# A change to a kernel

A Trainium2 kernel in raw Bass. Each change is traced through the code before it is run; then its result is given, and at the end why.

## The inputs

From the reference program:

~~~python
kernel_name = 'mk_gnn_preln_d1_gnn_r32_ac0c36'
~~~

The reference program's inputs, by name, type and shape:

~~~text
x: float32 [50000, 128]
src: int32 [50000]
dst: int32 [50000]
edge_attr_128: float32 [50000, 128]
L0_gnn_W1: float32 [256, 128]
L0_gnn_b1: float32 [128]
L0_gnn_W2: float32 [128, 128]
L0_gnn_b2: float32 [128]
L0_gnn_W3: float32 [128, 128]
L0_gnn_b3: float32 [128]
L0_gnn_ln_gamma: float32 [128]
L0_gnn_ln_beta: float32 [128]
~~~

## The kernel

This version passes the check below. Parts that the changes do not touch are left out, as marked.

~~~python
from contextlib import ExitStack
import concourse.bass as bass
from concourse import mybir
P = 128
ALU = mybir.AluOpType
ACT = mybir.ActivationFunctionType
AX_X = mybir.AxisListType.X
F32 = mybir.dt.float32
BF16 = mybir.dt.bfloat16
I32 = mybir.dt.int32
F32R = mybir.dt.float32r
ROWS = 4
GROUP = P * ROWS
WIN_QUADS = (22, 22, 22, 22, 20, 20)
WINS = len(WIN_QUADS)
WIDE = WIN_QUADS.count(WIN_QUADS[0])
QUADS = max(WIN_QUADS)
WIN_COLS = ROWS * QUADS
BLOCK = 4
EPS = 1e-5
UNROLL = 8
ACT_ROWS = 2
X_BUFS = 4
EDGE_BUFS = 4
OUT_BUFS = 4
PAIR = 2
KEEP = 8
LOOP_FROM = 6
LOAD_X_AHEAD = 5
LOAD_E_AHEAD = 4
GEN_COLS = 10
GEN_EDGE_BUFS = 4
class Turn:
    def __init__(self, g, phase=None, whole=None, general=False):
        self.g, self.phase, self.whole, self.general = g, phase, whole, general
    def ring(self, n):
        return 0 if self.general else self.phase % n
    def round(self, n):
        if self.general:
            return self.g
        return self.whole * (UNROLL // n) + self.phase // n
    def depth(self, n):
        return 1 if self.general else n
def wait_count(eng, sem, value):
    if isinstance(value, int) and value <= 0:
        return
    eng.wait_ge(sem, value)
def gnn_layer(nc, x, dst, edge, w1_dram, b1, w2, b2, w3, b3, gamma, beta, out):
    N, D = x.shape
    E = edge.shape[0]
    assert D == P and N % ROWS == 0 and E % BLOCK == 0
    GROUPS = -(-N // GROUP)
    LAST = GROUPS - 1
    LAST_BASE = N - GROUP
    LAST_SKIP = (LAST * GROUP - LAST_BASE) // ROWS
    DST_PARTS = 125
    RUN = E // DST_PARTS
    RUN_BLOCKS = RUN // BLOCK
    assert E % DST_PARTS == 0 and RUN % BLOCK == 0 and GROUPS <= P
    assert N <= 1 << 16 and RUN_BLOCKS <= P
    LAST_BLOCK = (E - P) // BLOCK
    SPAN = P // BLOCK
    assert sum(WIN_QUADS) == P and len(set(WIN_QUADS[WIDE:])) == 1 and (E - P) % BLOCK == 0
    FULL_BOUNDS = LAST * WINS
    LAST_FIRST = FULL_BOUNDS + 1
    BOUNDS = LAST_FIRST + WINS + 1
    WINDOWS = BOUNDS - 1
    TILES = -(-WINDOWS // P)
    TILE_ROWS = [min(P, WINDOWS - P * k) for k in range(TILES)]
    EARLY_TILES = 2
    EARLY = EARLY_TILES * P
    LATE = BOUNDS - EARLY
    assert EARLY < FULL_BOUNDS and max(EARLY, LATE) <= 512
    GEN_BATCHES = RUN // GEN_COLS
    assert RUN % GEN_COLS == 0 and GEN_BATCHES % GEN_EDGE_BUFS == 0
    LOOP_TURNS = (LAST - LOAD_X_AHEAD - LOOP_FROM) // UNROLL * UNROLL
    LOOP_TO = LOOP_FROM + LOOP_TURNS
    x_rows = x.rearrange("(q r) f -> q (r f)", r=ROWS)
    dst_runs = dst.rearrange("(q j) -> q j", j=RUN)
    edge_runs = edge.rearrange("(q j) f -> q (j f)", j=RUN)
    dst_flat = dst.rearrange("(e o) -> e o", o=1)
    with ExitStack() as ctx:
        def sb(name, shape, dt=F32):
            return ctx.enter_context(nc.sbuf_tensor(name, shape, dt))
        def ps(name, shape=(P, GROUP), dt=F32):
            return ctx.enter_context(nc.psum_tensor(name, list(shape), dt))
        def sem(name):
            return ctx.enter_context(nc.semaphore(name))
        w1 = sb("w1", [P, 2, P])
# ... lines 90 to 117 left out
        block_hi = sb("block_hi", [DST_PARTS, RUN_BLOCKS], BF16)
        block_lo = sb("block_lo", [DST_PARTS, RUN_BLOCKS], BF16)
        past_first = sb("past_first", [DST_PARTS, BOUNDS], BF16)
        run_pick = sb("run_pick", [DST_PARTS, BOUNDS], BF16)
# ... lines 122 to 129 left out
        faults_any = sb("faults_any", [1, 1])
# ... lines 131 to 163 left out
        h2_ps = ps("h2_ps")
        y_ps = [ps(f"y_ps{i}") for i in range(PAIR)]
# ... lines 166 to 174 left out
        s_ix = sem("index_steps")
# ... lines 176 to 208 left out
        s_biased = sem("y_ps_holds_b3")
        s_yps = sem("y_ps_ready")
        s_sq = sem("sum_sq_ready")
        s_std2 = sem("std2_ready")
        s_rstd2 = sem("rstd2_ready")
        s_scaled = sem("scaled_ready")
        s_out = sem("out_ready")
        s_ge = [sem(f"gen_edges_loaded{i}") for i in range(GEN_EDGE_BUFS)]
        s_ghot = sem("gen_hot_ready")
        s_gmm = sem("gen_batches_summed")
        s_grel = sem("gen_rel_steps")
        WEIGHT_LOADS = 9
        def all_turns(eng, turn):
            for i in range(-LOAD_E_AHEAD, LOOP_FROM):
                turn(lambda ahead, i=i: Turn(i + ahead, i + ahead, 0))
            with eng.Fori(0, LOOP_TURNS // UNROLL) as j:
                first = eng.snap(j * UNROLL)
                for u in range(UNROLL):
                    phase = LOOP_FROM + u
                    turn(lambda ahead, u=u, phase=phase: Turn(first + (phase + ahead), phase + ahead, j))
            for i in range(LOOP_TO, GROUPS + 4):
                turn(lambda ahead, i=i: Turn(i + ahead, i + ahead, 0))
        def there(t):
            return not isinstance(t.g, int) or 0 <= t.g < GROUPS
        def is_first(t):
            return isinstance(t.g, int) and t.g == 0
        def is_preloaded(t):
            return isinstance(t.g, int) and t.g < (1 if t.general else X_BUFS)
        def is_last(t):
            return isinstance(t.g, int) and t.g == LAST
        def kept(t):
            slot = t.g % KEEP if isinstance(t.g, int) else t.g & (KEEP - 1)
            if t.general:
                slot = 0
            return x_keep[:, bass.ds(slot, 1), :].rearrange("p o (r f) -> p (o r) f", r=ROWS)
        def add_kept(eng, t):
            eng.wait_ge(s_scaled, t.g + 1)
            eng.wait_ge(s_keep, t.g + 1)
            r = result[:, t.ring(OUT_BUFS), :, :]
            eng.tensor_tensor(r, r, kept(t), ALU.add).then_inc(s_out, 1)
        def store_result(eng, t, signal):
            skip = LAST_SKIP if is_last(t) else 0
            node = LAST_BASE + skip * ROWS if is_last(t) else t.g * GROUP
            eng.dma_start(out[bass.ds(node, GROUP - skip * ROWS), :].rearrange("(p r) f -> p (r f)", r=ROWS),
                          result[skip:P, t.ring(OUT_BUFS), :, :].rearrange("p r f -> p (r f)")) \
                .then_inc(signal, 16)
        def two_paths(eng, fast, general):
            eng.wait_ge(s_ix, IX_DONE)
            flag = eng.value_load(bad_i[0:1, 0:1], min_val=0, max_val=2 * P)
            with eng.If(flag < 1):
                fast()
            with eng.Else():
                general()
        def general_turns(eng, turn):
            turn(Turn(0, general=True))
            with eng.Fori(1, LAST) as g:
                turn(Turn(g, general=True))
            turn(Turn(LAST, general=True))
        IX_CLEAR = 1
        IX_PICK = (5, 7)
        IX_PAST = (8, 13)
        IX_ROWS = (10, 17)
        IX_STARTS = (12, 23)
        IX_FAULTS = 18
        IX_DONE = 20
        PREPARED = 2
        PARTS = (slice(0, EARLY), slice(EARLY, BOUNDS))
        TILE_PARTS = (range(0, EARLY_TILES), range(EARLY_TILES, TILES))
        block = ctx.enter_context(nc.Block())
        @block.sync
        def _(sp):
            sp.dma_start(dst_i[:, :], dst_runs).then_inc(s_dst, 16)
            with nc.allow_non_contiguous_dma("one first dst of each run"):
                sp.dma_start(next_i[0:DST_PARTS - 1, :], dst_runs[1:DST_PARTS, 0:1]).then_inc(s_next, 16)
            for tile, src in ((w1[:, 0, :], w1_dram[0:P, :]), (w1[:, 1, :], w1_dram[P:2 * P, :]),
                              (w2s[:, :], w2), (w3s[:, :], w3)):
                sp.dma_start(tile, src).then_inc(s_weights, 16)
            with nc.allow_non_contiguous_dma("a bias is a column"):
                for tile, src in ((b1c, b1), (b2c, b2)):
                    sp.dma_start(tile[:, :], src.rearrange("(p o) -> p o", o=1)).then_inc(s_weights, 16)
            for tile, src in ((b3_all, b3), (gamma_all, gamma), (beta_all, beta)):
                sp.dma_start(tile[:, :], bass.AP(src.tensor, 0, [[0, P], [1, P]])).then_inc(s_weights, 16)
            def is_hoisted(t):
                return isinstance(t.g, int) and t.g < EDGE_BUFS
            def load_windows(t):
                first = t.g * WINS
                _, starts = nc.values_load_multi_w_load_instructions(
                    start_i[0:1, bass.ds(first, WINS)], engines=[sp.engine],
                    min_val=0, max_val=E - P, skip_runtime_bounds_check_because="the index stage keeps starts within 0 and E - P")
                for w in range(WINS):
                    sp.dma_start(edges[:, t.ring(EDGE_BUFS), w, :], edge[bass.ds(starts[w], P), :]) \
                        .then_inc(s_e[t.ring(EDGE_BUFS)], 16)
            def load_edges(t):
                if not there(t) or is_hoisted(t):
                    return
                wait_count(sp, s_aggps, t.g - EDGE_BUFS + 1)
                load_windows(t)
            sp.wait_ge(s_ix, IX_STARTS[0])
            for g in range(EDGE_BUFS):
                load_windows(Turn(g, g, 0))
            def fast():
                def turn(at):
                    load_edges(at(LOAD_E_AHEAD))
                    if is_last(at(-2)):
                        sp.wait_ge(s_out, LAST + 1)
                        store_result(sp, at(-2), s_last_stored)
                        sp.wait_ge(s_last_stored, 16)
                sp.wait_ge(s_ix, IX_STARTS[1])
                all_turns(sp, turn)
            def general():
                for b in range(EDGE_BUFS):
                    sp.wait_ge(s_e[b], 16 * WINS)
                def turn(t):
                    with sp.Fori(0, GEN_BATCHES // GEN_EDGE_BUFS) as k:
                        for b in range(GEN_EDGE_BUFS):
                            sp.wait_ge(s_gmm, t.g * GEN_BATCHES + k * GEN_EDGE_BUFS + (b + 1))
                            sp.dma_start(gen_edges[:, b, :, :].rearrange("p c f -> p (c f)"),
                                         edge_runs[:, bass.ds((k * GEN_EDGE_BUFS + b) * GEN_COLS * P, GEN_COLS * P)]) \
                                .then_inc(s_ge[b], 16)
                general_turns(sp, turn)
            two_paths(sp, fast, general)
        @block.gpsimd
        def _(pool):
            groups = bound_row[:, 0:FULL_BOUNDS].rearrange("p (g w) -> p g w", w=WINS)
            wide, narrow = ROWS * WIN_QUADS[0], ROWS * WIN_QUADS[-1]
            pool.iota(groups[:, :, 0:WIDE], [[GROUP, LAST], [wide, WIDE]], base=0,
                      channel_multiplier=0, allow_small_or_imprecise_dtypes=True)
            pool.iota(groups[:, :, WIDE:WINS], [[GROUP, LAST], [narrow, WINS - WIDE]], base=WIDE * wide,
                      channel_multiplier=0, allow_small_or_imprecise_dtypes=True)
            pool.iota(bound_row[:, FULL_BOUNDS:LAST_FIRST], [[0, 1]], base=LAST * GROUP,
                      channel_multiplier=0, allow_small_or_imprecise_dtypes=True)
            pool.iota(bound_row[:, LAST_FIRST:LAST_FIRST + WIDE], [[wide, WIDE]], base=LAST_BASE,
                      channel_multiplier=0, allow_small_or_imprecise_dtypes=True)
            pool.iota(bound_row[:, LAST_FIRST + WIDE:BOUNDS], [[narrow, WINS - WIDE + 1]],
                      base=LAST_BASE + WIDE * wide,
                      channel_multiplier=0, allow_small_or_imprecise_dtypes=True).then_inc(s_iota, 1)
            for g in range(X_BUFS):
                pool.dma_start(x_in[:, g, :], x_rows[g * P:(g + 1) * P, :]).then_inc(s_x[g], 16)
# ... lines 347 to 352 left out
            pool.iota(group_node[:, :, :], [[1, ROWS], [ROWS, P]], base=0,
                      channel_multiplier=0, allow_small_or_imprecise_dtypes=True).then_inc(s_consts, 1)
            for part in range(2):
                pool.wait_ge(s_ix, IX_ROWS[part])
# ... lines 357 to 365 left out
            def wait_for_slot(t):
                if not there(t) or is_preloaded(t):
                    return
                wait_count(pool, s_hat, t.g - t.depth(X_BUFS) + 1)
                wait_count(pool, s_hat_act, t.g - t.depth(X_BUFS) + 1)
                wait_count(pool, s_keep, t.g - t.depth(X_BUFS) + 1)
            def load_x(t):
                if not there(t) or is_preloaded(t):
                    return
                row = LAST_BASE // ROWS if is_last(t) else t.g * P
                pool.dma_start(x_in[:, t.ring(X_BUFS), :], x_rows[bass.ds(row, P), :]) \
                    .then_inc(s_x[t.ring(X_BUFS)], 16)
            def wait_for_scaling(t):
                if not there(t):
                    return
                pool.wait_ge(s_nmean, t.g + 1)
            def keep_x(t):
                if not there(t):
                    return
                pool.wait_ge(s_x[t.ring(X_BUFS)], (t.round(X_BUFS) + 1) * 16)
                wait_count(pool, s_out, t.g - t.depth(KEEP) + 1)
                pool.tensor_tensor(kept(t), x_in[:, t.ring(X_BUFS), :].rearrange("p (r f) -> p r f", r=ROWS),
                                   beta_all[:, :].unsqueeze(1).to_broadcast([P, ROWS, P]), ALU.add) \
                    .then_inc(s_keep, 1)
            def store(t):
                pool.wait_ge(s_out, t.g + 1)
                store_result(pool, t, s_stored[t.ring(OUT_BUFS)])
            def add_and_store(t):
                if not there(t):
                    return
                add_kept(pool, t)
                store(t)
            def fast():
                def turn(at):
                    wait_for_slot(at(LOAD_X_AHEAD))
                    load_x(at(LOAD_X_AHEAD))
                    wait_for_scaling(at(2))
                    keep_x(at(3))
                    if not is_last(at(-2)):
                        add_and_store(at(-2))
                all_turns(pool, turn)
                for i in range(OUT_BUFS):
                    pool.wait_ge(s_stored[i], 16 * len(range(i, LAST, OUT_BUFS)))
            def general():
                def turn(t):
                    load_x(t)
                    keep_x(t)
                    add_and_store(t)
                general_turns(pool, turn)
                pool.wait_ge(s_stored[0], 16 * GROUPS)
            two_paths(pool, fast, general)
        @block.scalar
        def _(act):
# ... lines 419 to 433 left out
            act.wait_ge(s_prep, PREPARED)
            def std_x(t):
                if not there(t):
                    return
                act.wait_ge(s_var, t.g + 1)
                wait_count(act, s_rstd1, t.g - t.depth(PAIR) + 1)
                act.activation(std1[:, t.ring(PAIR), :], mean_var[:, t.ring(PAIR), :, 1], ACT.Sqrt,
                               bias=eps_col[:, :]).then_inc(s_std1, 1)
            def normalise_rows(t):
                if not there(t):
                    return
                act.wait_ge(s_nmean, t.g + 1)
                wait_count(act, s_xps, t.g - t.depth(PAIR) + 1)
                for r in range(ACT_ROWS):
                    last = act.activation(x_hat[:, t.ring(PAIR), r, :],
                                          x_in[:, t.ring(X_BUFS), r * P:(r + 1) * P], ACT.Identity,
                                          bias=neg_mean[:, t.ring(PAIR), r:r + 1],
                                          scale=rstd1[:, t.ring(PAIR), r:r + 1])
                last.then_inc(s_hat_act, 1)
            def relu_x(t):
                if not there(t):
                    return
                act.wait_ge(s_xps, t.g + 1)
                wait_count(act, s_h1ps, t.g - t.depth(PAIR) + 1)
                act.activation(x_hi[:, t.ring(PAIR), :], x_ps[t.ring(PAIR)][:, :], ACT.Relu).then_inc(s_xhi, 1)
            def copy_agg(t):
                if not there(t):
                    return
                act.wait_ge(s_aggps, t.g + 1)
                wait_count(act, s_h1ps, t.g - t.depth(PAIR) + 1)
                act.activation(agg_hi[:, t.ring(PAIR), :], agg_ps[t.ring(PAIR)][:, :], ACT.Copy).then_inc(s_agghi, 1)
            def relu_h1(t):
                if not there(t):
                    return
                act.wait_ge(s_h1ps, t.g + 1)
                wait_count(act, s_h2ps, t.g - t.depth(PAIR) + 1)
                act.activation(h1[:, t.ring(PAIR), :], h1_ps[:, :], ACT.Relu, bias=b1c[:, :]).then_inc(s_h1, 1)
            def relu_h2(t):
                if not there(t):
                    return
                act.wait_ge(s_h2ps, t.g + 1)
                wait_count(act, s_yps, t.g - t.depth(PAIR) + 1)
                act.activation(h2[:, t.ring(PAIR), :], h2_ps[:, :], ACT.Relu, bias=b2c[:, :]).then_inc(s_h2, 1)
            def place_b3(t):
                if not there(t):
                    return
                act.wait_ge(s_owned, 1 if is_first(t) else 2)
                wait_count(act, s_scaled, t.g - t.depth(PAIR) + 1)
                act.activation(y_ps[t.ring(PAIR)][:, :].rearrange("p (r f) -> p r f", r=ROWS),
                               b3c[:, :].unsqueeze(1).to_broadcast([P, ROWS, P]), ACT.Copy).then_inc(s_biased, 1)
            def sum_squares(t):
                if not there(t):
                    return
                act.wait_ge(s_yps, t.g + 1)
                for r in range(ROWS):
                    last = act.activation(squares[:, r, :], y_ps[t.ring(PAIR)][:, r * P:(r + 1) * P], ACT.Square,
                                          accum_out=sum_sq[:, t.ring(PAIR), r:r + 1])
                last.then_inc(s_sq, 1)
            def std_y(t):
                if not there(t):
                    return
                act.wait_ge(s_sq, t.g + 1)
                wait_count(act, s_rstd2, t.g - t.depth(PAIR) + 1)
                act.activation(std2[:, t.ring(PAIR), :], sum_sq[:, t.ring(PAIR), :], ACT.Sqrt,
                               bias=eps_col[:, :], scale=1.0 / D).then_inc(s_std2, 1)
            def fast():
                def turn(at):
                    ending = isinstance(at(0).g, int) and at(0).g >= LAST
                    if ending:
                        place_b3(at(-1))
                    sum_squares(at(-2))
                    std_y(at(-2))
                    relu_h1(at(0))
                    relu_x(at(1))
                    if not ending:
                        place_b3(at(-1))
                    copy_agg(at(1))
                    std_x(at(3))
                    normalise_rows(at(2))
                    relu_h2(at(0))
                all_turns(act, turn)
            def general():
                def turn(t):
                    for stage in (std_x, normalise_rows, relu_x, copy_agg, relu_h1, relu_h2, place_b3, sum_squares, std_y):
                        stage(t)
                general_turns(act, turn)
            two_paths(act, fast, general)
        @block.vector
        def _(dve):
            steps = [0]
            def step(ins):
                steps[0] += 1
                ins.then_inc(s_ix, 1)
                dve.wait_ge(s_ix, steps[0])
            dve.memset(ones_col[:, :], 1.0)
            dve.memset(ones_bf_col[:, :], 1.0)
            dve.memset(run_blocks_col[:, :], float(RUN_BLOCKS))
            dve.memset(faults[:, :], 0.0)
            dve.memset(eps_col[:, :], EPS)
            dve.memset(next_f[:, :], float(N))
            dve.memset(zeros[:, :], 0.0)
            step(dve.memset(zeros_bf[:, :], 0.0))
            assert steps[0] == IX_CLEAR
            dve.wait_ge(s_dst, 16)
            dve.wait_ge(s_next, 16)
            dve.tensor_copy(next_f[0:DST_PARTS - 1, :], next_i[0:DST_PARTS - 1, :])
            dve.tensor_copy(block_hi[:, :], dst_i[:, 0:RUN:BLOCK])
            dve.tensor_copy(first_f[:, :], dst_i[:, 0:1])
            step(dve.tensor_copy(dst_f[:, :], dst_i[:, :]))
            dve.tensor_tensor(block_lo[:, :], dst_f[:, 0:RUN:BLOCK], block_hi[:, :], ALU.subtract)
            step(dve.memset(first_f[0:1, :], -1.0))
            dve.wait_ge(s_iota, 1)
            for part in range(2):
# ... lines 547 to 551 left out
            def pass_blocks(part):
                cols = PARTS[part]
                dve.wait_ge(s_pick, part + 1)
                step(dve.tensor_tensor(past_block[:, cols], x_ps[part][0:RUN_BLOCKS, 0:cols.stop - cols.start],
                                       bound_row[0:RUN_BLOCKS, cols], ALU.is_lt))
                assert steps[0] == IX_PAST[part]
# ... lines 558 to 570 left out
            def find_first_blocks(part, counts):
                cols = PARTS[part]
                step(dve.tensor_scalar(start_f[:, cols], counts, -float(RUN_BLOCKS + 1), 0.0, ALU.add, ALU.max))
            def find_starts(to, of):
                return dve.tensor_scalar(start_i[:, to], start_f[:, of], float(LAST_BLOCK), float(BLOCK),
                                         ALU.min, ALU.mult)
# ... lines 577 to 579 left out
            dve.wait_ge(s_rank, 2)
            find_first_blocks(0, h1_ps[0:1, 0:EARLY])
            step(find_starts(slice(0, EARLY), slice(0, EARLY)))
            assert steps[0] == IX_STARTS[0]
            pass_blocks(1)
            dve.tensor_tensor(falls[:, RUN - 1:RUN], dst_f[:, RUN - 1:RUN], next_f[:, :], ALU.is_gt)
            step(dve.tensor_tensor(falls[:, 0:RUN - 1], dst_f[:, 0:RUN - 1], dst_f[:, 1:RUN], ALU.is_gt))
            step(dve.tensor_reduce(faults[0:DST_PARTS, TILES:TILES + 1], falls[:, :], AX_X, ALU.max))
            dve.wait_ge(s_rank, 3)
            find_rows(1, y_ps[1])
            ends = -(SPAN + RUN_BLOCKS + 0.5)
            dve.scalar_tensor_tensor(out=faults[:, 0:TILES - 1], in0=y_ps[1][:, TILES:2 * TILES - 1], scalar=ends,
                                     in1=row_f[:, 0:TILES - 1], op0=ALU.add, op1=ALU.is_gt)
            n = TILE_ROWS[TILES - 1]
            step(dve.scalar_tensor_tensor(out=faults[0:n, TILES - 1:TILES], in0=y_ps[1][0:n, 2 * TILES - 1:2 * TILES],
                                          scalar=ends, in1=row_f[0:n, TILES - 1:TILES], op0=ALU.add, op1=ALU.is_gt))
            assert steps[0] == IX_FAULTS
            dve.wait_ge(s_rank, 4)
            dve.wait_ge(s_faults, 1)
            step(dve.tensor_reduce(faults_any[:, :], agg_ps[1][0:1, 0:TILES + 1], AX_X, ALU.max))
            step(dve.tensor_copy(bad_i[:, :], faults_any[:, :]))
            assert steps[0] == IX_DONE
            find_first_blocks(1, h2_ps[0:1, 0:LATE])
            step(find_starts(slice(EARLY, FULL_BOUNDS), slice(EARLY, FULL_BOUNDS)))
            step(find_starts(slice(FULL_BOUNDS, GROUPS * WINS), slice(LAST_FIRST, WINDOWS)))
            assert steps[0] == IX_STARTS[1]
            dve.wait_ge(s_consts, 1)
            dve.wait_ge(s_bound, 1)
            def split_w1():
                dve.wait_ge(s_weights, 16 * WEIGHT_LOADS)
                dve.wait_ge(s_split, 1)
                dve.tensor_tensor(w1_lo[:, :, :], w1[:, :, :], w1_hi[:, :, :].bitcast(F32), ALU.subtract) \
                    .then_inc(s_split, 1)
            def subtract_bounds(k):
                n = TILE_ROWS[k]
                dve.wait_ge(s_win[k], 16)
                dve.tensor_scalar(dst_rel[0:n, k, :], dst_win[0:n, k, :], bound_col[0:n, k:k + 1], None,
                                  ALU.subtract).then_inc(s_rel, 1)
            def copy_first_located():
                dve.wait_ge(s_turned, 1)
                dve.tensor_copy(dst_loc[:, 0:P], y_ps[0][:, 0:P]).then_inc(s_loc, 1)
                dve.wait_ge(s_loc, 1)
            def copy_located():
                dve.wait_ge(s_turned, 2)
                dve.tensor_copy(dst_loc[:, P:FULL_BOUNDS], y_ps[1][:, 0:FULL_BOUNDS - P])
                dve.tensor_copy(dst_loc[:, FULL_BOUNDS:GROUPS * WINS], y_ps[1][:, LAST_FIRST - P:WINDOWS - P]) \
                    .then_inc(s_loc, 1)
            def x_rows_of(t):
                return x_in[:, t.ring(X_BUFS), :].rearrange("p (r f) -> p r f", r=ROWS)
            def x_stats(t):
                if not there(t):
                    return
                dve.wait_ge(s_x[t.ring(X_BUFS)], (t.round(X_BUFS) + 1) * 16)
                for r in range(ROWS):
                    last = dve.bn_stats(stats[:, t.ring(PAIR), r, :], x_rows_of(t)[:, r, :])
                last.then_inc(s_stats, 1)
                dve.wait_ge(s_stats, t.g + 1)
            def x_mean_var(t):
                if not there(t):
                    return
                for r in range(ROWS):
                    last = dve.bn_aggr(mean_var[:, t.ring(PAIR), r, :], stats[:, t.ring(PAIR), r, :])
                last.then_inc(s_var, 1)
            def reciprocal_x(t):
                if not there(t):
                    return
                dve.wait_ge(s_std1, t.g + 1)
                wait_count(dve, s_hat_act, t.g - t.depth(PAIR) + 1)
                dve.reciprocal(rstd1[:, t.ring(PAIR), :], std1[:, t.ring(PAIR), :]).then_inc(s_rstd1, 1)
            def negative_mean(t):
                if not there(t):
                    return
                dve.wait_ge(s_rstd1, t.g + 1)
                dve.scalar_tensor_tensor(out=neg_mean[:, t.ring(PAIR), :], in0=mean_var[:, t.ring(PAIR), 0:ACT_ROWS, 0],
                                         scalar=-1.0, in1=rstd1[:, t.ring(PAIR), 0:ACT_ROWS],
                                         op0=ALU.mult, op1=ALU.mult).then_inc(s_nmean, 1)
            def normalise(t):
                if not there(t):
                    return
                wait_count(dve, s_xps, t.g - t.depth(PAIR) + 1)
                for r in range(ACT_ROWS, ROWS):
                    last = dve.tensor_scalar(x_hat[:, t.ring(PAIR), r, :], x_rows_of(t)[:, r, :],
                                             mean_var[:, t.ring(PAIR), r, 0:1], rstd1[:, t.ring(PAIR), r:r + 1],
                                             ALU.subtract, ALU.mult)
                last.then_inc(s_hat, 1)
            def low_x(t):
                if not there(t):
                    return
                dve.wait_ge(s_xhi, t.g + 1)
                dve.scalar_tensor_tensor(out=x_lo[:, t.ring(PAIR), :], in0=x_ps[t.ring(PAIR)][:, :], scalar=0.0,
                                         in1=x_hi[:, t.ring(PAIR), :].bitcast(F32), op0=ALU.max,
                                         op1=ALU.subtract).then_inc(s_xlo, 1)
            def low_agg(t):
                if not there(t):
                    return
                dve.wait_ge(s_agghi, t.g + 1)
                dve.tensor_tensor(agg_lo[:, t.ring(PAIR), :], agg_ps[t.ring(PAIR)][:, :],
                                  agg_hi[:, t.ring(PAIR), :].bitcast(F32), ALU.subtract).then_inc(s_agglo, 1)
            def make_one_hot(t):
                if not there(t):
                    return
                wait_count(dve, s_aggps, t.g - PAIR + 1)
                dve.tensor_tensor(
                    one_hot[:, t.ring(PAIR), :, :],
                    local_node[:, :, :].rearrange("p r c -> p (r c)").unsqueeze(1).to_broadcast([P, WINS, WIN_COLS]),
                    dst_loc[:, bass.ds(t.g * WINS, WINS)].unsqueeze(2).to_broadcast([P, WINS, WIN_COLS]),
                    ALU.is_equal).then_inc(s_hot, 1)
            def reciprocal_y(t):
                if not there(t):
                    return
                dve.wait_ge(s_std2, t.g + 1)
                dve.reciprocal(rstd2[:, t.ring(PAIR), :], std2[:, t.ring(PAIR), :]).then_inc(s_rstd2, 1)
            def scale_y(t):
                if not there(t):
                    return
                dve.wait_ge(s_rstd2, t.g + 1)
                wait_count(dve, s_stored[t.ring(OUT_BUFS)], t.round(OUT_BUFS) * 16)
                for r in range(ROWS):
                    last = dve.scalar_tensor_tensor(
                        out=result[:, t.ring(OUT_BUFS), r, :], in0=y_ps[t.ring(PAIR)][:, r * P:(r + 1) * P],
                        scalar=rstd2[:, t.ring(PAIR), r:r + 1], in1=gamma_all[:, :], op0=ALU.mult, op1=ALU.mult)
                last.then_inc(s_scaled, 1)
            def fast():
                def turn(at):
                    if is_first(at(-1)):
                        copy_located()
                    if not is_first(at(2)):
                        x_stats(at(3))
                    reciprocal_x(at(2))
                    if not is_first(at(2)):
                        x_mean_var(at(3))
                    if is_first(at(3)):
                        subtract_bounds(0)
                    reciprocal_y(at(-2))
                    negative_mean(at(2))
                    scale_y(at(-2))
                    low_x(at(1))
                    low_agg(at(1))
                    normalise(at(2))
                    if is_first(at(2)):
                        x_stats(at(3))
                        x_mean_var(at(3))
                        copy_first_located()
                    make_one_hot(at(2))
                    if is_first(at(2)):
                        split_w1()
                    if is_first(at(1)):
                        for k in range(1, TILES):
                            subtract_bounds(k)
                    if is_last(at(-2)):
                        dve.wait_ge(s_out, LAST)
                        add_kept(dve, at(-2))
                all_turns(dve, turn)
            def general():
                split_w1()
                dve.tensor_copy(gen_rel[:, :], dst_f[:, :]).then_inc(s_grel, 1)
                def turn(t):
                    x_stats(t)
                    dve.memset(faults_any[:, :], 0.0)
                    x_mean_var(t)
                    reciprocal_x(t)
                    negative_mean(t)
                    normalise(t)
                    low_x(t)
                    dve.wait_ge(s_prep, PREPARED)
                    dve.wait_ge(s_grel, t.g + 1)
                    if is_last(t):
                        dve.tensor_scalar(gen_rel[:, :], gen_rel[:, :], float(LAST * GROUP - LAST_BASE), None,
                                          ALU.add).then_inc(s_grel, 1)
                        dve.wait_ge(s_grel, LAST + 2)
                    with dve.Fori(0, GEN_BATCHES // PAIR) as k:
                        for b in range(PAIR):
                            dve.wait_ge(s_gmm, t.g * GEN_BATCHES + k * PAIR + (b + GEN_EDGE_BUFS - PAIR + 1))
                            for c in range(GEN_COLS):
                                last = dve.tensor_scalar(
                                    gen_hot[:, b, c, :], group_node[:, :, :].rearrange("p r q -> p (r q)"),
                                    gen_rel[:, bass.ds((k * PAIR + b) * GEN_COLS + c, 1)], None, ALU.is_equal)
                            last.then_inc(s_ghot, 1)
                    if not is_last(t):
                        dve.wait_ge(s_ghot, (t.g + 1) * GEN_BATCHES)
                        dve.tensor_scalar(gen_rel[:, :], gen_rel[:, :], -float(GROUP), None,
                                          ALU.add).then_inc(s_grel, 1)
                    low_agg(t)
                    reciprocal_y(t)
                    scale_y(t)
                general_turns(dve, turn)
            two_paths(dve, fast, general)
        @block.tensor
        def _(pe):
# ... lines 769 to 774 left out
            for part in range(2):
                cols = PARTS[part]
                pick = x_ps[part][0:RUN_BLOCKS, 0:cols.stop - cols.start]
                pe.wait_ge(s_ix, IX_PICK[part])
                pe.matmul(pick, block_hi[:, :], run_pick[:, cols], start=True, stop=False)
                pe.matmul(pick, block_lo[:, :], run_pick[:, cols], start=False, stop=True).then_inc(s_pick, 1)
            def rank_rows(counts, tiles, ahead):
                for at, k in enumerate(tiles):
                    n, cols = TILE_ROWS[k], slice(k * P + ahead, k * P + ahead + TILE_ROWS[k])
                    pe.matmul(counts[0:n, at:at + 1], past_first[:, cols], run_blocks_col[0:DST_PARTS, :],
                              start=True, stop=False)
                    last = pe.matmul(counts[0:n, at:at + 1], past_block[:, cols], ones_bf_col[0:RUN_BLOCKS, :],
                                     start=False, stop=True)
                return last
            def rank_along(counts, part):
                cols = PARTS[part]
                row = counts[0:1, 0:cols.stop - cols.start]
                pe.matmul(row, run_blocks_col[0:DST_PARTS, :], past_first[:, cols], start=True, stop=False)
                pe.matmul(row, ones_bf_col[0:RUN_BLOCKS, :], past_block[:, cols], start=False, stop=True) \
                    .then_inc(s_rank, 1)
            pe.wait_ge(s_ix, IX_PAST[0])
            rank_rows(agg_ps[0], TILE_PARTS[0], 0).then_inc(s_rank, 1)
            rank_along(h1_ps, 0)
            pe.wait_ge(s_ix, IX_PAST[1])
            rank_rows(y_ps[1], TILE_PARTS[1], 0)
            rank_rows(y_ps[1][:, TILES:2 * TILES], range(TILES), 1).then_inc(s_rank, 1)
            rank_along(h2_ps, 1)
            pe.wait_ge(s_ix, IX_FAULTS)
            pe.wait_ge(s_bound, 1)
            pe.matmul(agg_ps[1][0:1, 0:TILES + 1], ones_col[:, :], faults[:, :], start=True, stop=True) \
                .then_inc(s_faults, 1)
            pe.wait_ge(s_consts, 1)
            def keep_clock_up(products):
                for _ in range(products):
                    pe.matmul(h2_ps[0:RUN_BLOCKS, 0:LATE], block_hi[:, :], run_pick[:, PARTS[1]], start=True, stop=True)
            def wait_for_weights():
                pe.wait_ge(s_prep, PREPARED)
                pe.wait_ge(s_split, 2)
                pe.wait_ge(s_weights, 16 * WEIGHT_LOADS)
            def turn_dst(tiles, y):
                for k in tiles:
                    n = TILE_ROWS[k]
                    pe.wait_ge(s_rel, k + 1)
                    at = (k - tiles.start) * P
                    last = pe.transpose(y[:, at:at + n], dst_rel[0:n, k, :], ident[0:n, 0:n])
                last.then_inc(s_turned, 1)
            def own_y_ps(i):
                pe.matmul(y_ps[i][:, :], zeros_bf[:, 0:P], zeros_bf[:, :], start=True, stop=True).then_inc(s_owned, 1)
            def turn_x(t):
                if not there(t):
                    return
                pe.wait_ge(s_hat, t.g + 1)
                pe.wait_ge(s_hat_act, t.g + 1)
                wait_count(pe, s_xlo, t.g - t.depth(PAIR) + 1)
                for r in range(ROWS):
                    last = pe.transpose(x_ps[t.ring(PAIR)][:, r * P:(r + 1) * P], x_hat[:, t.ring(PAIR), r, :],
                                        ident[:, :])
                last.then_inc(s_xps, 1)
            def sum_windows(t):
                if not there(t):
                    return
                pe.wait_ge(s_hot, t.g + 1)
                pe.wait_ge(s_e[t.ring(EDGE_BUFS)], (t.round(EDGE_BUFS) + 1) * (16 * WINS))
                wait_count(pe, s_agglo, t.g - PAIR + 1)
                sums = agg_ps[t.ring(PAIR)][:, :].rearrange("p (r q) -> p r q", r=ROWS)
# ... lines 840 to 846 left out
            def layer1(t):
                if not there(t):
                    return
                pe.wait_ge(s_xlo, t.g + 1)
                pe.wait_ge(s_agglo, t.g + 1)
                wait_count(pe, s_h1, t.g)
                for k, (hi, lo) in enumerate(((x_hi, x_lo), (agg_hi, agg_lo))):
                    pe.matmul(h1_ps[:, :], w1_hi[:, k, :], lo[:, t.ring(PAIR), :], start=(k == 0), stop=False)
                    pe.matmul(h1_ps[:, :], w1_hi[:, k, :], hi[:, t.ring(PAIR), :], start=False, stop=False)
                    last = pe.matmul(h1_ps[:, :], w1_lo[:, k, :], hi[:, t.ring(PAIR), :], start=False, stop=(k == 1))
                last.then_inc(s_h1ps, 1)
            def layer2(t):
                if not there(t):
                    return
                pe.wait_ge(s_h1, t.g + 1)
                wait_count(pe, s_h2, t.g)
                pe.matmul(h2_ps[:, :], w2s[:, :], h1[:, t.ring(PAIR), :], start=True, stop=True).then_inc(s_h2ps, 1)
            def layer3(t):
                if not there(t):
                    return
                pe.wait_ge(s_h2, t.g + 1)
                pe.wait_ge(s_biased, t.g + 1)
                y = y_ps[t.ring(PAIR)]
                for r in range(ROWS):
                    last = pe.matmul(y[:, r * P:(r + 1) * P], h2[:, t.ring(PAIR), r * P:(r + 1) * P], w3c[:, :],
                                     start=False, stop=(r == ROWS - 1), skip_group_check=True)
                last.then_inc(s_yps, 1)
            def fast():
                turn_dst(range(0, 1), y_ps[0])
                keep_clock_up(12)
                def turn(at):
                    if is_first(at(0)):
                        wait_for_weights()
                    layer1(at(0))
                    turn_x(at(1))
                    sum_windows(at(1))
                    if is_last(at(0)):
                        layer3(at(-1))
                        layer2(at(0))
                    else:
                        layer2(at(0))
                        layer3(at(-1))
                    if is_first(at(1)):
                        pe.wait_ge(s_loc, 1)
                        own_y_ps(0)
                    if is_first(at(0)):
                        turn_dst(range(1, TILES), y_ps[1])
                    if is_first(at(-1)):
                        pe.wait_ge(s_loc, 2)
                        own_y_ps(1)
                all_turns(pe, turn)
            def general():
                wait_for_weights()
                own_y_ps(0)
                own_y_ps(1)
                pe.sem_inc(s_gmm, GEN_EDGE_BUFS)
                def sum_all(t):
                    wait_count(pe, s_agglo, t.g)
                    pe.matmul(agg_ps[0][:, :], zeros[:, 0:P], zeros[:, :], start=True, stop=False)
                    with pe.Fori(0, GEN_BATCHES // GEN_EDGE_BUFS) as k:
                        for b in range(GEN_EDGE_BUFS):
                            nth = pe.snap(t.g * (GEN_BATCHES // GEN_EDGE_BUFS) + k)
                            pe.wait_ge(s_ge[b], (nth + 1) * 16)
                            pe.wait_ge(s_ghot, nth * GEN_EDGE_BUFS + b + 1)
                            for c in range(GEN_COLS):
                                last = pe.matmul(agg_ps[0][:, :], gen_edges[:, b, c, :], gen_hot[:, b % PAIR, c, :],
                                                 start=False, stop=False)
                            last.then_inc(s_gmm, 1)
                    pe.matmul(agg_ps[0][:, :], zeros[:, 0:P], zeros[:, :], start=False, stop=True) \
                        .then_inc(s_aggps, 1)
                def turn(t):
                    for stage in (turn_x, sum_all, layer1, layer2, layer3):
                        stage(t)
                general_turns(pe, turn)
            two_paths(pe, fast, general)
_INS = ["x", "dst", "edge_attr_128", "L0_gnn_W1", "L0_gnn_b1", "L0_gnn_W2", "L0_gnn_b2", "L0_gnn_W3", "L0_gnn_b3",
        "L0_gnn_ln_gamma", "L0_gnn_ln_beta"]
def kernel(**inputs):
    import numpy as _np
    import concourse.bacc as _bacc
    from concourse import mybir as _mybir
    from concourse.bass_utils import run_bass_kernel_spmd as _run
    nc = _bacc.Bacc("TRN2", target_bir_lowering=False, num_devices=1)
    arrays, args = {}, []
    for name in _INS:
        a = _np.ascontiguousarray(inputs[name])
        arrays[f"in_{name}_dram"] = a
        args.append(nc.dram_tensor(f"in_{name}_dram", a.shape, _mybir.dt.from_np(a.dtype), kind="ExternalInput").ap())
    shape = _np.shape(inputs["x"])
    args.append(nc.dram_tensor("out_0_dram", shape, _mybir.dt.from_np(_np.dtype("float32")),
# ... lines 937 to 941 left out
~~~

## The check

Each version is built for the chip and then run in the instruction-level simulator with its race detector on. The run must end, and the outputs must be finite and agree with the reference within bounds. A version can fail by a data race, a semaphore race, a deadlock, NaN or inf, wrong values, a read of memory that it has not written, or a refusal by the build. The simulator fills memory that was never written with NaN and refuses most reads of bytes that still belong to an earlier tile.

## Change 1, to the kernel above

~~~diff
--- before.py
+++ after.py
@@ -18,27 +18,23 @@
 WIN_COLS = ROWS * QUADS
 BLOCK = 4
 EPS = 1e-5
-UNROLL = 8
 ACT_ROWS = 2
 X_BUFS = 4
 EDGE_BUFS = 4
 OUT_BUFS = 4
 PAIR = 2
 KEEP = 8
-LOOP_FROM = 6
 LOAD_X_AHEAD = 5
 LOAD_E_AHEAD = 4
 GEN_COLS = 10
 GEN_EDGE_BUFS = 4
 class Turn:
-    def __init__(self, g, phase=None, whole=None, general=False):
-        self.g, self.phase, self.whole, self.general = g, phase, whole, general
+    def __init__(self, g, general=False):
+        self.g, self.general = g, general
     def ring(self, n):
-        return 0 if self.general else self.phase % n
+        return 0 if self.general else self.g % n
     def round(self, n):
-        if self.general:
-            return self.g
-        return self.whole * (UNROLL // n) + self.phase // n
+        return self.g if self.general else self.g // n
     def depth(self, n):
         return 1 if self.general else n
 def wait_count(eng, sem, value):
@@ -73,8 +69,6 @@
     assert EARLY < FULL_BOUNDS and max(EARLY, LATE) <= 512
     GEN_BATCHES = RUN // GEN_COLS
     assert RUN % GEN_COLS == 0 and GEN_BATCHES % GEN_EDGE_BUFS == 0
-    LOOP_TURNS = (LAST - LOAD_X_AHEAD - LOOP_FROM) // UNROLL * UNROLL
-    LOOP_TO = LOOP_FROM + LOOP_TURNS
     x_rows = x.rearrange("(q r) f -> q (r f)", r=ROWS)
     dst_runs = dst.rearrange("(q j) -> q j", j=RUN)
     edge_runs = edge.rearrange("(q j) f -> q (j f)", j=RUN)
@@ -218,16 +212,9 @@
         s_gmm = sem("gen_batches_summed")
         s_grel = sem("gen_rel_steps")
         WEIGHT_LOADS = 9
-        def all_turns(eng, turn):
-            for i in range(-LOAD_E_AHEAD, LOOP_FROM):
-                turn(lambda ahead, i=i: Turn(i + ahead, i + ahead, 0))
-            with eng.Fori(0, LOOP_TURNS // UNROLL) as j:
-                first = eng.snap(j * UNROLL)
-                for u in range(UNROLL):
-                    phase = LOOP_FROM + u
-                    turn(lambda ahead, u=u, phase=phase: Turn(first + (phase + ahead), phase + ahead, j))
-            for i in range(LOOP_TO, GROUPS + 4):
-                turn(lambda ahead, i=i: Turn(i + ahead, i + ahead, 0))
+        def all_turns(turn):
+            for i in range(-LOAD_E_AHEAD, GROUPS + 4):
+                turn(lambda ahead, i=i: Turn(i + ahead))
         def there(t):
             return not isinstance(t.g, int) or 0 <= t.g < GROUPS
         def is_first(t):
@@ -305,7 +292,7 @@
                 load_windows(t)
             sp.wait_ge(s_ix, IX_STARTS[0])
             for g in range(EDGE_BUFS):
-                load_windows(Turn(g, g, 0))
+                load_windows(Turn(g))
             def fast():
                 def turn(at):
                     load_edges(at(LOAD_E_AHEAD))
@@ -314,7 +301,7 @@
                         store_result(sp, at(-2), s_last_stored)
                         sp.wait_ge(s_last_stored, 16)
                 sp.wait_ge(s_ix, IX_STARTS[1])
-                all_turns(sp, turn)
+                all_turns(turn)
             def general():
                 for b in range(EDGE_BUFS):
                     sp.wait_ge(s_e[b], 16 * WINS)
@@ -403,7 +390,7 @@
                     keep_x(at(3))
                     if not is_last(at(-2)):
                         add_and_store(at(-2))
-                all_turns(pool, turn)
+                all_turns(turn)
                 for i in range(OUT_BUFS):
                     pool.wait_ge(s_stored[i], 16 * len(range(i, LAST, OUT_BUFS)))
             def general():
@@ -499,7 +486,7 @@
             def fast():
                 def turn(at):
                     ending = isinstance(at(0).g, int) and at(0).g >= LAST
-                    if ending:
+                    if is_last(at(0)):
                         place_b3(at(-1))
                     sum_squares(at(-2))
                     std_y(at(-2))
@@ -508,10 +495,16 @@
                     if not ending:
                         place_b3(at(-1))
                     copy_agg(at(1))
-                    std_x(at(3))
-                    normalise_rows(at(2))
+                    if is_first(at(2)):
+                        normalise_rows(at(2))
+                        std_x(at(3))
+                    else:
+                        std_x(at(3))
+                        normalise_rows(at(2))
+                    if is_last(at(0)):
+                        place_b3(at(0))
                     relu_h2(at(0))
-                all_turns(act, turn)
+                all_turns(turn)
             def general():
                 def turn(t):
                     for stage in (std_x, normalise_rows, relu_x, copy_agg, relu_h1, relu_h2, place_b3, sum_squares, std_y):
@@ -599,10 +592,11 @@
             step(dve.tensor_reduce(faults_any[:, :], agg_ps[1][0:1, 0:TILES + 1], AX_X, ALU.max))
             step(dve.tensor_copy(bad_i[:, :], faults_any[:, :]))
             assert steps[0] == IX_DONE
+            def find_late_starts():
+                step(find_starts(slice(EARLY, FULL_BOUNDS), slice(EARLY, FULL_BOUNDS)))
+                step(find_starts(slice(FULL_BOUNDS, GROUPS * WINS), slice(LAST_FIRST, WINDOWS)))
+                assert steps[0] == IX_STARTS[1]
             find_first_blocks(1, h2_ps[0:1, 0:LATE])
-            step(find_starts(slice(EARLY, FULL_BOUNDS), slice(EARLY, FULL_BOUNDS)))
-            step(find_starts(slice(FULL_BOUNDS, GROUPS * WINS), slice(LAST_FIRST, WINDOWS)))
-            assert steps[0] == IX_STARTS[1]
             dve.wait_ge(s_consts, 1)
             dve.wait_ge(s_bound, 1)
             def split_w1():
@@ -699,14 +693,16 @@
                         out=result[:, t.ring(OUT_BUFS), r, :], in0=y_ps[t.ring(PAIR)][:, r * P:(r + 1) * P],
                         scalar=rstd2[:, t.ring(PAIR), r:r + 1], in1=gamma_all[:, :], op0=ALU.mult, op1=ALU.mult)
                 last.then_inc(s_scaled, 1)
+            x_stats(Turn(0))
+            x_mean_var(Turn(0))
             def fast():
                 def turn(at):
                     if is_first(at(-1)):
                         copy_located()
-                    if not is_first(at(2)):
+                    if not is_first(at(2)) and not is_first(at(3)):
                         x_stats(at(3))
                     reciprocal_x(at(2))
-                    if not is_first(at(2)):
+                    if not is_first(at(2)) and not is_first(at(3)):
                         x_mean_var(at(3))
                     if is_first(at(3)):
                         subtract_bounds(0)
@@ -717,26 +713,28 @@
                     low_agg(at(1))
                     normalise(at(2))
                     if is_first(at(2)):
-                        x_stats(at(3))
-                        x_mean_var(at(3))
                         copy_first_located()
                     make_one_hot(at(2))
                     if is_first(at(2)):
+                        x_stats(at(3))
+                        x_mean_var(at(3))
                         split_w1()
                     if is_first(at(1)):
                         for k in range(1, TILES):
                             subtract_bounds(k)
+                        find_late_starts()
                     if is_last(at(-2)):
                         dve.wait_ge(s_out, LAST)
                         add_kept(dve, at(-2))
-                all_turns(dve, turn)
+                all_turns(turn)
             def general():
                 split_w1()
                 dve.tensor_copy(gen_rel[:, :], dst_f[:, :]).then_inc(s_grel, 1)
                 def turn(t):
-                    x_stats(t)
-                    dve.memset(faults_any[:, :], 0.0)
-                    x_mean_var(t)
+                    if not is_first(t):
+                        x_stats(t)
+                        dve.memset(faults_any[:, :], 0.0)
+                        x_mean_var(t)
                     reciprocal_x(t)
                     negative_mean(t)
                     normalise(t)
@@ -806,7 +804,7 @@
             pe.wait_ge(s_consts, 1)
             def keep_clock_up(products):
                 for _ in range(products):
-                    pe.matmul(h2_ps[0:RUN_BLOCKS, 0:LATE], block_hi[:, :], run_pick[:, PARTS[1]], start=True, stop=True)
+                    pe.matmul(y_ps[1][0:RUN_BLOCKS, 0:LATE], block_hi[:, :], run_pick[:, PARTS[1]], start=True, stop=True)
             def wait_for_weights():
                 pe.wait_ge(s_prep, PREPARED)
                 pe.wait_ge(s_split, 2)
@@ -872,8 +870,9 @@
                                      start=False, stop=(r == ROWS - 1), skip_group_check=True)
                 last.then_inc(s_yps, 1)
             def fast():
+                keep_clock_up(5)
                 turn_dst(range(0, 1), y_ps[0])
-                keep_clock_up(12)
+                keep_clock_up(3)
                 def turn(at):
                     if is_first(at(0)):
                         wait_for_weights()
@@ -894,7 +893,7 @@
                     if is_first(at(-1)):
                         pe.wait_ge(s_loc, 2)
                         own_y_ps(1)
-                all_turns(pe, turn)
+                all_turns(turn)
             def general():
                 wait_for_weights()
                 own_y_ps(0)
~~~

### Trace

1. The hunks in order.
 - Constants and `Turn`: `phase` and `whole` go; `ring` is `g % n`, `round` is `g // n`.
 - `LOOP_TURNS` and `LOOP_TO` go. `all_turns` loses `eng`, the `Fori` and the `snap`, and becomes a Python range from -4 to GROUPS+3.
 - sync: `Turn(g)` for the hoisted groups; `all_turns(turn)`. gpsimd: the call only.
 - scalar: early `place_b3(at(-1))` only at turn LAST; `place_b3(at(0))` added at turn LAST (y_ps, s_biased, s_scaled); `normalise_rows` and `std_x` swapped when `at(2)` is group 0.
 - vector: late starts move into fast (start_i, start_f, s_ix); group 0 statistics go before the branch (stats, mean_var, s_stats, s_var); group 1 statistics go after `make_one_hot`; general skips statistics and the `faults_any` memset for group 0.
 - tensor: `keep_clock_up` targets y_ps[1] instead of h2_ps; 5 products before `turn_dst`, 3 after.

2. `Turn` arithmetic. In the old loop g = 8j + phase, so the ring was phase % n = g % n for n of 2 or 4, and the round was j*(8/n) + phase//n = g//n. At g = 17 with n = 4 the old code had j = 1, phase 9: ring 1, round 2+2 = 4. The new code gives ring 1, round 4. Negative turns are cut by `there(t)`. General still uses g and ring 0, and `Turn(g, general=True)` fits the new signature.

3. Does any call keep the old signature? The five fast paths call `all_turns(turn)`, and the hoist uses `Turn(g)`. `kept`, `bass.ds(first, WINS)` and `x_rows[bass.ds(row, P), :]` took integers already in the prologue and epilogue. The turns run are the same set, once each.

4. Late starts and s_ix. DVE steps: `bad_i` is 20, `find_first_blocks(1, ...)` is 21, still before the branch. `find_late_starts` gives 22 and 23, and its assert on `IX_STARTS[1]` = 23 holds because nothing else calls `step` between them. It is traced once, in the turn where `at(1)` is group 0, i = -1. In general s_ix stops at 21, and no printed general path waits for 23.

5. Does sync, waiting for 23 before its fast turns, close a cycle with DVE? Before step 23 DVE needs `low_agg(0)`, hence `sum_windows(0)`, hence s_e[0] at 96. Those six loads are hoisted before the branch, after `IX_STARTS[0]` = 12. The `subtract_bounds(k)` calls wait for s_win, whose producers are in left-out gpsimd lines behind IX_ROWS (10, 17). Nothing up to the end of i = -1 needs group 4 edges, so the wait ends.

6. Memory of the late starts. Sync's hoisted loads read start_i columns 0 to 23; the late writes begin at EARLY = 256. Group 4 and later are read behind `sp.wait_ge(s_ix, IX_STARTS[1])`. start_f is complete at step 21, which DVE itself waits for. No overlap is left unordered.

7. Statistics of group 0. `x_stats(Turn(0))` waits for s_x[0] >= 16, loaded by gpsimd before its IX_ROWS waits. s_stats becomes 1 and is waited for, then s_var becomes 1. Fast i = -3 now excludes `is_first(at(3))`, and i = -2 excludes `is_first(at(2))`, then does group 1 later: group 0 once, group 1 once. General: t = 0 is skipped, and t = 1 waits for s_stats >= 2 after its own increment. `faults_any` was already copied to bad_i, and no later read needs the skipped memset.

8. Can mean_var be overwritten too early? At i = -2 group 1 uses slot 1, never used before. At i = 0, `x_mean_var(3)` writes slot 1 after `reciprocal_x(2)` waited for s_std1 >= 3, so `std_x(1)` has read it; `normalise(1)` is an earlier DVE instruction, and DVE's own wait for s_stats >= 4 in `x_stats(3)` covers it. In general, group 1 follows a `reciprocal_x(0)` that waited for s_std1 >= 1.

9. ACT swap at i = -2. Old DVE order gave s_var = 2 late too, after `copy_first_located` could be reached. Now `normalise_rows(0)` waits for s_nmean >= 1, which DVE gives after `reciprocal_x(0)`; that needs `std_x(0)` from i = -3. `std_x(1)` waits for s_var >= 2, which DVE gives after `copy_first_located` (s_turned 1 from tensor, needing s_rel 1 from i = -3) and `make_one_hot(0)`. Neither needs `std_x(1)`. Had the old ACT order stayed, `std_x(1)` would only have delayed group 0.

10. `keep_clock_up` into y_ps[1]. Who still reads that bank? DVE reads it in `find_rows(1, y_ps[1])` and the two fault operations, ending at step 18. Tensor passes `pe.wait_ge(s_ix, IX_FAULTS)` and then the IX_DONE = 20 wait, so all five early products come later. The body of `find_rows` is left out, but its call precedes step 18. The shape is RUN_BLOCKS partitions by LATE <= 512 columns, one fp32 bank.

11. Why not h2_ps: DVE's step 21 reads `h2_ps[0:1, 0:LATE]` after tensor may pass step 20, so early products there would collide. The new target avoids that bank. h2_ps is next written by `layer2(0)`, which waits for s_h1 >= 1; that descends from `low_x(0)`, a DVE instruction after step 21. Meanwhile `turn_dst` uses y_ps[0], another bank. The next use of y_ps[1] is `turn_dst(range(1, TILES), y_ps[1])` on tensor itself; matmuls complete in program order by the Trainium skill's page "TensorE: Matmul & The Clock Gate". `copy_located` waits for s_turned >= 2, and `own_y_ps(1)` for s_loc >= 2, before ACT may place b3 there (s_owned 2).

12. `place_b3` at the end. Turn LAST-1: group LAST-2. Turn LAST: group LAST-1 early, group LAST late. Turn LAST+1: `ending` is true and `is_last(at(0))` false, so none. Each group once, in order, so s_biased ends at GROUPS.

13. Is y_ps[LAST % 2] free then? It held LAST-2. The wait is s_scaled >= LAST-1, which means LAST-2 was scaled by DVE; ACT's `sum_squares(LAST-2)` is earlier in the same turn and its result was consumed through s_sq, std2 and rstd2. Tensor's `layer3(LAST-1)` writes the other bank. The skill's PSUM page says engine writes leave has_written alone, so the bits `own_y_ps` set still make `start=False` accumulate onto b3.

14. Does that wait block `relu_h2(LAST)` for ever? DVE's `scale_y(LAST-2)` in turn LAST needs `std_y(LAST-2)`, already issued by ACT, and s_stored for group LAST-6, stored by gpsimd turns earlier. Nothing there needs `relu_h2(LAST)`. Tensor does `layer3(LAST-1)` before `layer2(LAST)`, needing s_h2 of LAST-1, given in turn LAST-1. No cycle.

15. Weighing. No step found a fault. The riskiest new access is the clock-keeping product in y_ps[1] before `turn_dst`, closed by `pe.wait_ge(s_ix, IX_FAULTS)`; the riskiest new order is step 23 inside the fast turns, closed by the hoisted loads of groups 0 to 3. What remains open is how the builder takes the longer unrolled streams and their many register loads in sync, on which no printed line speaks. The forecast is a pass.

Verdict before the run: it passes the check (chance of passing: 88 in 100).

### Result

The version passed the check. It also gave the right result on a Trainium2 chip.

## Why change 1 passed

A near version failed with a data race:

~~~text
PsumBankConflict: PSUM bank conflict (core 0): PE WRITE(h2_ps) and the earlier DVE READ(h2_ps) both use PSUM bank 5, partitions 0-31, and nothing orders them: the earlier instruction is DVE instruction #36 and engine PE is only synchronized with DVE instructions through #35.
Prior Instruction I-9031 : DVE TensorScalarPtr wait:S[index_steps]>=20 out=[dt.float32@start_f_set+256:[[590, 1], [1, 334]]] in=[dt.float32@h2_ps_set:[[512, 1], [1, 334]], -101, 0] op0=AluOpType.add reverse0=False op1=AluOpType.max reverse1=False apply_transpose=False is_tensor_scalar_addr=False is_scalar_tensor_tensor=False is_tensor_tensor_scan=False negate_second_output=False  update:S[index_steps]++1
[cut]
~~~

From that version to this one:

~~~diff
--- before.py
+++ after.py
@@ -805,5 +805,5 @@
             def keep_clock_up(products):
                 for _ in range(products):
-                    pe.matmul(h2_ps[0:RUN_BLOCKS, 0:LATE], block_hi[:, :], run_pick[:, PARTS[1]], start=True, stop=True)
+                    pe.matmul(y_ps[1][0:RUN_BLOCKS, 0:LATE], block_hi[:, :], run_pick[:, PARTS[1]], start=True, stop=True)
             def wait_for_weights():
                 pe.wait_ge(s_prep, PREPARED)
~~~

The riskiest change is `keep_clock_up(5)`, now placed before `turn_dst(range(0, 1), y_ps[0])`. At that point PE's latest waits on DVE's index steps are `pe.wait_ge(s_ix, IX_FAULTS)` (18) and the wait for IX_DONE (20) in `two_paths`. DVE's next step, `find_first_blocks(1, h2_ps[0:1, 0:LATE])`, still reads h2_ps.

In the old kernel the products did go to h2_ps, but all 12 followed `turn_dst`. Its wait for `s_rel` is met only by `subtract_bounds(0)`, which comes after that read on DVE. The five early products lack that protection.

What keeps this version right is the new target, `y_ps[1][0:RUN_BLOCKS, 0:LATE]`. DVE's last printed index-stage read of y_ps[1] is in step 18, which PE has waited for.

The near version differs in that line alone and still names h2_ps. Its message shows the pair: a PE WRITE(h2_ps) against the DVE read of 334 columns adding -101, in bank 5, partitions 0-31. PE is synchronised through DVE instruction #35, and the read is #36.

The deciding rule is that two engines on one PSUM bank and quadrant must be ordered. It comes from the message, and the Trainium skill's page "PSUM — Partial Sum Buffer" states it too.

The trace in hindsight. The forecast was right. Steps 10 and 11 decided it: they placed the five early products after step 18 and named the step 21 read of h2_ps as the collision avoided, which the near run confirms.

Step 9 is false in "Old DVE order gave s_var = 2 late too, after copy_first_located could be reached": the old code ran `x_mean_var(at(3))` before `copy_first_located()`, so s_var reached 2 earlier. Its no-deadlock finding does not depend on this.

Step 10 leans on `find_rows`, whose body is left out; only its call before step 18 is printed. Step 5 leans on the left-out gpsimd lines that feed s_win.

The pass settles step 15's doubt about how the builder takes the unrolled streams and sync's register loads.

To carry over. When filler matmuls move ahead of a wait, check which engine reads of their PSUM bank that wait had ordered, and whether the waits still in front cover the last read of the bank they now write.
